# Masked cross-attention, causal self-attention and a top-8-of-64 expert layer

A Trainium2 kernel in raw Bass, and a series of changes to it. Each change is traced through the code, then its result is given.

The kernel runs cross-attention over the memory blocks that hold valid entries, then causal self-attention, then a router that picks 8 of 64 experts for each of 256 tokens. The experts are worked in 16 teams of 4, and `rounds` gives each team's trip count, 32 token slots per expert and round. Team weights go through `ring`, four slots of `store`: the sync queue fills all of them for teams 0 to 3, and later loads are split, with the second tail half of `down_proj` issued by the scalar engine. Each transfer raises `s_w[r]` by 16, the tensor engine waits on it before reading the slot, and `s_y`, raised by the last matmul of each round, releases the slot. Matmuls start and complete in program order, as the Trainium skill states under "TensorE: Matmul & The Clock Gate", so that increment covers every earlier matmul of the round.

## The inputs

The reference program's inputs, by name, type and shape:

~~~text
x: float32 [1, 256, 512]
ctx_2048: float32 [1, 4096, 512]
mask_BxS2_bk0: bool [1, 4096]
L0_attn_w_qkv: float32 [512, 1536]
L0_attn_w_out: float32 [512, 512]
L0_attn_q_gain: float32 [16]
L0_ffn_gate_w: float32 [512, 64]
L0_ffn_gate_proj_w: float32 [64, 512, 192]
L0_ffn_up_proj_w: float32 [64, 512, 192]
L0_ffn_down_proj_w: float32 [64, 192, 512]
~~~

## The kernel

This version passes the check below. Parts that the changes do not touch are left out, as marked.

~~~python
import numpy as np
import concourse.bass as bass
from concourse import mybir
from contextlib import ExitStack
F32 = mybir.dt.float32
BF16 = mybir.dt.bfloat16
F32R = mybir.dt.float32r
I32 = mybir.dt.int32
U8 = mybir.dt.uint8
ALU = mybir.AluOpType
ACT = mybir.ActivationFunctionType
AX = mybir.AxisListType
P = 128
TOK, D = 256, 512
TH = TOK // P
DC = D // P
MEM = 4096
GRP = 512
NG = MEM // GRP
KC = GRP // P
HEADS, HD = 16, 32
HG = 4
EXP_N, TOPK, INTER = 64, 8, 192
TEAM = 4
TEAMS = EXP_N // TEAM
BLK = P // TEAM
RING = 4
LAPS = TEAMS // RING
EARLY = 3
FIXED = EARLY * TEAM
LATE = TEAMS - EARLY
AHEAD = 20000
MAIN_I = P
TAIL_I = INTER - MAIN_I
EPS_LN, EPS_UNIT = 1e-5, 1e-6
XSCALE = float(1.0 / np.sqrt(np.float32(D)))
BIG = 1e30
LOWEST = -3.0e38
def perceiver(nc, x, ctxm, mask, w_qkv, w_out, q_gain, gate_w, gate_proj, up_proj, down_proj,
              rope_cs, out):
    es = ExitStack()
    with es:
        def sb(name, shape, dt=F32):
            return es.enter_context(nc.sbuf_tensor(name, shape, dt))
        def sem(name):
            return es.enter_context(nc.semaphore(name))
        psum = es.enter_context(nc.psum_tensor("psum", [P, 8, 512], F32))
        bank = [psum[:, i, :] for i in range(8)]
        ident = sb("ident", [P, P])
        ident_b = sb("ident_b", [P, P], BF16)
        causal_b = sb("causal_b", [P, 3, P], BF16)
        order_row = sb("order_row", [EXP_N, EXP_N])
        order_col = sb("order_col", [EXP_N, 1])
        turn_row = sb("turn_row", [EXP_N, EXP_N])
        warm = sb("warm", [1, 1])
        slot_no = sb("slot_no", [P, TOK // BLK, BLK])
        ones_b = sb("ones_b", [P, P], BF16)
        ones_f = sb("ones_f", [P, HD])
        later_b = sb("later_b", [P, TH, TOK], BF16)
        col_i = sb("col_i", [P, 1])
        row8 = sb("row8", [NG, NG])
        x_sb = sb("x_sb", [P, TH, D])
        xn = sb("xn", [P, TH, D])
        xnT = sb("xnT", [P, DC, TOK])
        stats = sb("stats", [P, TH, 6])
        meanvar = sb("meanvar", [P, TH, 2])
# ... lines 67 to 78 left out
        before = sb("before", [NG, 1])
        plan = sb("plan", [1, 16], I32)
        any_valid = sb("any_valid", [P, 1])
        GU_W = DC * INTER
        DOWN_AT = 2 * GU_W
        TAIL_AT = DOWN_AT + D
        SLOT_W = TAIL_AT + D // 2
        TEAM_W = TEAM * SLOT_W
# ... lines 87 to 89 left out
            def carve(shape, dt=F32):
                n = int(np.prod(shape[1:])) * (4 if dt == F32 else 2) // 4
                assert pos[0] + n <= end, (pos, n, end)
                a = store[:, pos[0]:pos[0] + n]
                pos[0] += n
                if dt != F32:
                    a = a.bitcast(dt)
                names = "abcd"[:len(shape) - 1]
                if len(names) > 1:
                    a = a.rearrange(f"p ({' '.join(names)}) -> p {' '.join(names)}",
                                    **{k: v for k, v in zip(names[:-1], shape[1:])})
                return a
            return carve
        ring = [store[:, r * TEAM_W:(r + 1) * TEAM_W].rearrange("p (e n) -> p e n", e=TEAM) for r in range(RING)]
        LAST = EARLY * TEAM_W
        END = RING * TEAM_W + 7168
# ... lines 106 to 161 left out
        a_scale = sb("a_scale", [P, TH])
        place_T = sb("place_T", [P, TOK], F32R)
        y_parts = sb("y_parts", [P, 2, D], F32R)
        w_slot = sb("w_slot", [P, 1])
# ... lines 166 to 172 left out
        s_max = sb("s_max", [P, 2, TH * 4])
        s_nmax = sb("s_nmax", [P, 2, TH * 4])
        logits = sb("logits", [P, TH, EXP_N])
        top8 = sb("top8", [P, TH, 8])
        cut = sb("cut", [P, TH, EXP_N])
        ntop = sb("ntop", [P, TH])
        rsum = sb("rsum", [P, TH])
        turns = sb("turns", [1, EXP_N], I32)
        cnt_i = sb("cnt_i", [1, TEAMS], I32)
        radix = sb("radix", [1, TEAMS])
        spare = sb("spare", [1, TEAMS])
        packs = sb("packs", [1, 2], I32)
        rounds = sb("rounds", [1, TEAMS], I32)
        s_x = sem("x_loaded")
        s_mask = sem("mask_loaded")
        s_const = sem("constants_ready")
        s_gpc = sem("gpsimd_chain")
        s_dve = sem("dve_chain")
        s_dvl = sem("dve_loop_chain")
        s_flag = sem("flags_ready")
        s_pos = sem("positions_ready")
# ... lines 194 to 243 left out
        s_ex = sem("router_exp_ready")
        s_ch = sem("chosen_ready")
        s_rw = sem("router_weights_ready")
        s_rank = sem("ranks_in_psum")
        s_num = sem("sizes_in_psum")
        s_flp = sem("tables_flipped_in_psum")
        s_flc = sem("tables_flipped")
        s_tnp = sem("tables_in_turn_order_in_psum")
        s_tn = sem("tables_in_turn_order")
        s_warm = sem("silu_table_in")
        s_pk0 = sem("first_pick_written")
        s_xp1 = sem("first_parts_ready")
        s_xr1 = sem("first_rest_ready")
        s_xp2 = sem("second_parts_ready")
        s_xp = sem("third_parts_ready")
        s_trn = sem("turn_table_ready")
        s_lst = sem("turn_lists_in_psum")
        s_cnt = sem("turns_and_rounds_ready")
        s_rk = sem("rank_table_ready")
        s_ap = sem("rank_less_slot_ready")
# ... lines 264 to 268 left out
        s_xgc = sem("gathered_ready")
        s_w = [sem(f"weights_loaded_{r}") for r in range(RING)]
        s_gu = sem("gate_up_in_psum")
        s_si = sem("silu_ready")
        s_h = sem("hidden_ready")
        s_htp = sem("hiddenT_in_psum")
        s_ht = sem("hiddenT_ready")
        s_y = sem("expert_out_in_psum")
        s_ws = sem("slot_weight_ready")
        s_yh = sem("weighted_out_first_part")
# ... lines 279 to 284 left out
        QK_BANKS = (6, 7, 0, 1)
        PT_BANKS = (6, 7, 0)
        class Chain:
            def __init__(self, eng, s, base=0):
                self.eng, self.s, self.base, self.n = eng, s, base, 0
            def step(self, ins, wait=True):
                self.n += 1
                ins.then_inc(self.s, 1)
                if wait:
                    self.wait()
            def wait(self):
                self.eng.wait_ge(self.s, self.base + self.n)
        ctx_rows = ctxm[0].rearrange("(g c p) d -> g p c d", g=NG, p=P)
        def tail_of(lane, e, half):
            cols = slice(half * (D // 2), (half + 1) * (D // 2))
            return (lane[half * TAIL_I:(half + 1) * TAIL_I, TAIL_AT:SLOT_W],
                    down_proj[bass.ds(e, 1), MAIN_I:, cols].rearrange("e r n -> (e r) n"))
        @block.sync
        def _(sp):
            sp.dma_start(mask_u8[:, :], mask[0].rearrange("(g n) -> g n", g=NG)).then_inc(s_mask, 16)
            sp.dma_start(x_sb[:, :, :], x[0].rearrange("(h p) d -> p h d", p=P)).then_inc(s_x, 16)
            sp.wait_ge(s_plan, 1)
            n = sp.value_load(plan[0:1, 15:16], min_val=1, max_val=NG // 2)
            with sp.Fori(0, n) as i:
                pair = [sp.value_load(plan[0:1, bass.ds(i * 2 + j, 1)], min_val=0, max_val=NG - 1) for j in range(2)]
                sp.wait_ge(s_o, 2 * i + 2)
                for j, g in enumerate(pair):
                    sp.dma_start(ctx[:, j], ctx_rows[g]).then_inc(s_ctx[j], 16)
            sp.dma_start(wqkv_sb, w_qkv.rearrange("(p c) n -> p c n", c=DC)).then_inc(s_wq, 16)
            sp.dma_start(wout_sb, w_out.rearrange("(c p) n -> p c n", c=DC)).then_inc(s_wo, 16)
            sp.dma_start(gate_sb[:, :, :], gate_w.rearrange("(p c) n -> p c n", c=DC)).then_inc(s_gw, 16)
            def team_of(q):
                return [sp.value_load(turns[0:1, bass.ds(q * TEAM + j, 1)], min_val=0, max_val=EXP_N - 1) for j in range(TEAM)]
            def load_team(team, r, tails=2):
                for j, e in enumerate(team):
                    lane = ring[r][:, j]
                    parts = [(lane[:, 0:GU_W], gate_proj[bass.ds(e, 1)].rearrange("e (p c) n -> p (e c n)", c=DC)),
                             (lane[:, GU_W:DOWN_AT], up_proj[bass.ds(e, 1)].rearrange("e (p c) n -> p (e c n)", c=DC)),
                             (lane[:, DOWN_AT:TAIL_AT], down_proj[bass.ds(e, 1), 0:MAIN_I].rearrange("e r n -> (e r) n"))]
                    for dst, src in parts + [tail_of(lane, e, half) for half in range(tails)]:
                        sp.dma_start(dst, src).then_inc(s_w[r], 16)
            for r in range(EARLY - 1):
                load_team(range(r * TEAM, (r + 1) * TEAM), r)
            sp.wait_ge(s_x1, 2)
            load_team(range((EARLY - 1) * TEAM, EARLY * TEAM), EARLY - 1)
            sp.wait_ge(s_op, 2)
            sp.wait_ge(s_cnt, 2)
            load_team(team_of(EARLY), EARLY)
            done = sp.alloc_register("sp_done")
            sp.reg_mov(done, 0)
            def reload(q, r):
                count = sp.value_load(rounds[0:1, bass.ds(q - RING, 1)], min_val=1, max_val=TOK // BLK)
                sp.reg_add(done, done, count)
                team = team_of(q)
                sp.wait_ge(s_y, sp.snap(done))
                load_team(team, r, tails=1)
            with sp.Fori(1, LAPS) as lap:
                for r in range(RING):
                    reload(lap * RING + r, r)
            for h in range(TH):
                sp.wait_ge(s_fin, h + 1)
                sp.dma_start(out[0, h * P:(h + 1) * P, :], x_sb[:, h]).then_inc(s_out, 16)
            sp.wait_ge(s_out, 32)
        def inverse_root(dve, ch, y, v, t):
            yi, vi = y.bitcast(I32), v.bitcast(I32)
            ch.step(dve.tensor_scalar(yi, vi, 1, None, ALU.logical_shift_right))
            ch.step(dve.tensor_scalar(yi, yi, -1.0, float(0x5F3759DF), ALU.mult, ALU.add))
            for _ in range(3):
                ch.step(dve.tensor_tensor(t, y, y, ALU.mult))
                ch.step(dve.scalar_tensor_tensor(t, t, -0.5, v, ALU.mult, ALU.mult))
                ch.step(dve.scalar_tensor_tensor(y, t, 1.5, y, ALU.add, ALU.mult))
        def rotate(eng, ch, h, src, dst, parts):
            cos = cs_sb[:, h, 0, :].unsqueeze(1).to_broadcast([P, HEADS // 2, HD // 2])
            sin = cs_sb[:, h, 1, :].unsqueeze(1).to_broadcast([P, HEADS // 2, HD // 2])
            pairs, out = (t.rearrange("p (a d) -> p a d", d=2 * HD) for t in (src, dst))
            t1, t2 = pairs[:, :, 0:HD // 2], pairs[:, :, HD // 2:HD]
            bits = [parts[:, n].rearrange("p (a d) -> p a d", d=HD // 2) for n in range(4)]
            for bit, t, f in zip(bits, (t1, t2, t1, t2), (cos, sin, sin, cos)):
                ch.step(eng.tensor_tensor(bit, t, f, ALU.mult), wait=False)
            ch.wait()
            ch.step(eng.tensor_tensor(out[:, :, 0:HD // 2], bits[0], bits[1], ALU.subtract), wait=False)
            return eng.tensor_tensor(out[:, :, HD // 2:HD], bits[2], bits[3], ALU.add)
# ... lines 367 to 379 left out
        def transpose_half(pe, b, h):
            for c in range(DC):
                last = pe.transpose(bank[b][:, c * P:(c + 1) * P], xn[:, h, c::DC], ident[:, :])
            last.then_inc(s_xnt, 1)
        def half_of_xnT(h):
            return xnT[:, :, h * P:(h + 1) * P]
        def chunks(b):
            return bank[b].rearrange("p (c t) -> p c t", c=DC)
        @block.gpsimd
        def _(pool):
# ... lines 390 to 397 left out
            pool.affine_select(out=later_b[:, :, :], in_=later_b[:, :, :], compare_op=ALU.is_gt, fill=0.0,
                               base=0, pattern=[[-P, TH], [1, TOK]], channel_multiplier=-1).then_inc(s_const, 1)
            pool.iota(col_i[:, :], pattern=[[0, 1]], base=0, channel_multiplier=1,
                      allow_small_or_imprecise_dtypes=True).then_inc(s_const, 1)
# ... lines 402 to 443 left out
            pool.wait_ge(s_rw, 1)
            pool.wait_ge(s_cnt, 2)
            step = pool.alloc_register("pool_step")
            pool.reg_mov(step, 0)
            def rounds_of(q, table):
                count = pool.value_load(rounds[0:1, bass.ds(q, 1)], min_val=1, max_val=TOK // BLK)
                cols = bass.ds(q * TEAM, TEAM)
                def over_slots(t):
                    return t[:, :, cols].unsqueeze(3).to_broadcast([P, TH, TEAM, BLK])
                with pool.Fori(0, count) as r:
                    v = pool.snap(step)
                    slots = slot_no[:, bass.ds(r, 1), :].unsqueeze(1).to_broadcast([P, TH, TEAM, BLK])
                    pool.wait_ge(s_pk, v + 1)
                    pool.tensor_tensor(apart, over_slots(table[:, 1]), slots, ALU.subtract).then_inc(s_ap, 1)
                    pool.wait_ge(s_pk, v + 2)
                    pool.wait_ge(s_mtp, v + 1)
                    pool.tensor_tensor(mix_t, pick_t, over_slots(table[:, 0]), ALU.mult).then_inc(s_mx, 1)
                    pool.reg_add(step, step, 1)
            with pool.Fori(0, EARLY) as q:
                rounds_of(q, rw_rank)
            pool.wait_ge(s_tn, 1)
            with pool.Fori(EARLY, TEAMS) as q:
                rounds_of(q, turned)
            pool.wait_ge(s_pk, pool.snap(step) + 1)
            pool.tensor_tensor(apart, apart, apart, ALU.subtract).then_inc(s_ap, 1)
        @block.vector
        def _(dve):
            ch = Chain(dve, s_dve)
            for q in range(TEAMS // 2):
                ch.step(dve.memset(radix[:, q::TEAMS // 2], float(8 ** q)), wait=False)
            dve.memset(place_T[:, :].bitcast(F32), 0.0).then_inc(s_mt, 1)
            dve.memset(y_parts[:, :, :].bitcast(F32), 0.0).then_inc(s_yl, 1)
            for h in range(TH):
                dve.memset(bank[4 + 2 * h], 0.0).then_inc(s_o, 1)
            ch.step(dve.memset(o_acc, 0.0), wait=False)
            ch.step(dve.memset(alpha[:, :], 0.0), wait=False)
            ch.step(dve.memset(l_run[:, :], 0.0), wait=False)
            ch.step(dve.memset(m_run[:, :], LOWEST), wait=False)
            dve.wait_ge(s_const, 4)
            ch.step(dve.tensor_copy(col_b[:, :], col_i[0:EXP_N, :]), wait=False)
            dve.wait_ge(s_mask, 16)
            dve.tensor_reduce(flag_b[:, :], mask_u8[:, :], AX.X, ALU.max).then_inc(s_flag, 1)
            dve.wait_ge(s_flag, 1)
            ch.step(dve.tensor_copy(flag[:, :], flag_b[:, :]), wait=False)
            ch.step(dve.tensor_scalar(bias8[:, :], mask_u8[:, :], 1.0, BIG, ALU.subtract, ALU.mult))
            dve.wait_ge(s_pos, 1)
            ch.step(dve.tensor_scalar(after[:, :], col_i[0:NG, :], bank[2][0:NG, 1:2], bank[2][0:NG, 0:1], ALU.add, ALU.subtract))
            ch.step(dve.tensor_scalar(before[:, :], bank[2][0:NG, 0:1], after[:, :], flag[:, :], ALU.subtract, ALU.mult))
            dve.tensor_scalar(pick_b[:, :], row8[:, :], after[:, :], before[:, :], ALU.subtract, ALU.is_equal).then_inc(s_pick, 1)
# ... lines 493 to 495 left out
            half_n = plan[0:1, 15:16]
            ch.step(dve.tensor_scalar(half_n, bank[2][0:1, 1:2], 1.0, None, ALU.add))
            ch.step(dve.tensor_scalar(half_n, half_n, 1, None, ALU.arith_shift_right))
            ch.step(dve.tensor_scalar(half_n, half_n, 1.0, None, ALU.max))
# ... lines 500 to 508 left out
            STEPS = 13
            with dve.Fori(0, n) as i:
                lc = Chain(dve, s_dvl, base=i * STEPS)
                for h in range(TH):
                    dve.wait_ge(s_o, 2 * i + h + 1)
                    dve.scalar_tensor_tensor(o_acc[:, h], o_acc[:, h], alpha[:, h:h + 1], bank[4 + 2 * h],
                                             ALU.mult, ALU.add).then_inc(s_oc, 1)
                for j in range(2):
                    dve.tensor_scalar(bias_g[:, j], bias8[:, :], pick[:, bass.ds(2 * i + j, 1)], None,
                                      ALU.mult).then_inc(s_bias, 1)
                def copy_ctxT(j):
                    for c in (1, 3):
                        dve.wait_ge(s_t, 2 * DC * i + DC * j + c + 1)
                        dve.tensor_copy(ctxT[:, j, c], bank[c]).then_inc(s_td, 1)
                def first_max(h):
                    hs = slice(h, h + 1)
                    dve.wait_ge(s_s, 4 * i + h + 1)
                    lc.step(dve.tensor_reduce(m_grp[:, 0, hs], bank[4 + 2 * h], AX.X, ALU.max))
                    lc.step(dve.tensor_tensor(m_low[:, hs], m_run[:, hs], m_grp[:, 0, hs], ALU.max), wait=False)
                def second_max(h):
                    hs = slice(h, h + 1)
                    dve.wait_ge(s_s, 4 * i + 2 + h + 1)
                    lc.step(dve.tensor_reduce(m_grp[:, 1, hs], bank[5 + 2 * h], AX.X, ALU.max))
                    dve.tensor_scalar(nbias[:, hs], m_grp[:, 1, hs], m_low[:, hs], -XSCALE, ALU.max, ALU.mult).then_inc(s_nb, 1)
                    lc.step(dve.tensor_tensor(m_new[:, hs], m_low[:, hs], m_grp[:, 1, hs], ALU.max))
                    dve.tensor_tensor(m_diff[:, hs], m_run[:, hs], m_new[:, hs], ALU.subtract).then_inc(s_md, 1)
                def copy_probsT(h):
                    dve.wait_ge(s_pt, 4 * i + 2 * h + 2)
                    dve.tensor_copy(probsT[:, h, 1], bank[2 * h + 1].rearrange("p (k t) -> p k t", k=KC)).then_inc(s_ptd, 1)
# ... lines 538 to 555 left out
            for h in range(TH):
                ch.step(dve.scalar_tensor_tensor(x_sb[:, h], o_acc[:, h], a_scale[:, h:h + 1], x_sb[:, h],
                                                 ALU.mult, ALU.add), wait=False)
            ch.wait()
            for h in range(TH):
                dve.wait_ge(s_o, 2 * n + h + 1)
                dve.scalar_tensor_tensor(x_sb[:, h], bank[4 + 2 * h], o_scale[:, h:h + 1], x_sb[:, h],
                                         ALU.mult, ALU.add).then_inc(s_x1, 1)
                dve.wait_ge(s_x1, h + 1)
                half_norm(dve, ch, h)
# ... lines 566 to 587 left out
            def row_max(u):
                g, p = u // 2, u % 2
                b, banks, heads = g % 2, slice(2 + 2 * p, 4 + 2 * p), slice(2 * p, 2 * p + 2)
                top = s_max[:, b].rearrange("p (h r) -> p h r", h=TH)
                dve.wait_ge(s_sc, u + 1)
                ch.step(dve.tensor_reduce(top[:, 1, heads], psum[:, banks, 0:2 * P], AX.X, ALU.max), wait=False)
                ch.step(dve.tensor_reduce(top[:, 0, heads], psum[:, banks, 2 * P:3 * P], AX.X, ALU.max))
                dve.tensor_tensor(s_nmax[:, b].rearrange("p (h r) -> p h r", h=TH)[:, :, heads], top[:, :, heads],
                                  q_neg[:, :, 4 * g + 2 * p:4 * g + 2 * p + 2], ALU.mult).then_inc(s_nm, 1)
            row_max(0)
            row_max(1)
            for g in range(HG):
# ... lines 600 to 608 left out
                ch.step(dve.reciprocal(y_inv, bank[1][:, TOK:2 * TOK]))
                dve.tensor_tensor(xnT[:, g, :], bank[1][:, 0:TOK], y_inv, ALU.mult).then_inc(s_yn, 1)
            for h in range(TH):
                dve.wait_ge(s_op, h + 1)
                dve.tensor_tensor(x_sb[:, h], x_sb[:, h], bank[4 + h], ALU.add).then_inc(s_x2, 1)
                dve.wait_ge(s_x2, h + 1)
                half_norm(dve, ch, h)
# ... lines 616 to 619 left out
            for h in range(TH):
                dve.wait_ge(s_lg, h + 1)
                ch.step(dve.tensor_copy(logits[:, h], bank[h][:, 0:EXP_N]))
                ch.step(dve.max(top8[:, h], logits[:, h]))
                dve.tensor_scalar(ntop[:, h:h + 1], top8[:, h, 0:1], -1.0, None, ALU.mult).then_inc(s_tv, 1)
                ch.step(dve.match_replace(cut[:, h], top8[:, h], logits[:, h], LOWEST))
                dve.tensor_tensor(chosen_b[:, h], cut[:, h], logits[:, h], ALU.not_equal).then_inc(s_ch, 1)
            dve.wait_ge(s_ch, 2)
            dve.wait_ge(s_ex, 2)
            ch.step(dve.tensor_tensor(rexp, rexp, chosen_b, ALU.mult))
            ch.step(dve.tensor_reduce(rsum[:, :], rexp, AX.X, ALU.add))
            ch.step(dve.reciprocal(rsum[:, :], rsum[:, :]))
            dve.tensor_tensor(rw, rexp, rsum[:, :].unsqueeze(2).to_broadcast([P, TH, EXP_N]), ALU.mult).then_inc(s_rw, 1)
            dve.wait_ge(s_rank, 1)
            dve.scalar_tensor_tensor(rank, bank[2][:, 0:TH * EXP_N].rearrange("p (h e) -> p h e", h=TH), 1.0,
                                     chosen_b, ALU.add, ALU.mult).then_inc(s_rk, 1)
            dve.wait_ge(s_tables, 11)
            dve.wait_ge(s_rk, 1)
            dve.tensor_tensor(pick_0, rank[:, :, 0:TEAM].unsqueeze(3).to_broadcast([P, TH, TEAM, BLK]),
                              slot_no[:, 0:1, :].unsqueeze(1).to_broadcast([P, TH, TEAM, BLK]), ALU.is_equal).then_inc(s_pk0, 1)
            dve.wait_ge(s_num, 1)
            n_col, n_row = bank[3][0:EXP_N, 0:1], bank[3][0:EXP_N, EXP_N:2 * EXP_N]
            ch.step(dve.tensor_scalar(size_key[0:EXP_N], n_col, float(EXP_N), order_col[:, :], ALU.mult, ALU.add), wait=False)
            ch.step(dve.scalar_tensor_tensor(size_keys[0:EXP_N], n_row, float(EXP_N), order_row[:, :], ALU.mult, ALU.add), wait=False)
            ch.step(dve.tensor_copy(size[0:EXP_N], n_col))
            ch.step(dve.tensor_scalar(larger[0:EXP_N], size_keys[0:EXP_N], size_key[0:EXP_N], None, ALU.is_gt))
            ch.step(dve.tensor_reduce(place[0:EXP_N], larger[0:EXP_N], AX.X, ALU.add))
            dve.tensor_scalar(turn[0:EXP_N], turn_row[:, :], place[0:EXP_N], None, ALU.is_equal).then_inc(s_trn, 1)
            dve.wait_ge(s_lst, 1)
            lists = bank[1][0:1, 0:2 * EXP_N]
            ch.step(dve.tensor_reduce(cnt_i[:, :], lists[:, EXP_N:].rearrange("p (q e) -> p q e", e=TEAM), AX.X, ALU.max))
            ch.step(dve.tensor_scalar(cnt_i[:, :], cnt_i[:, :], float(BLK - 1), None, ALU.add))
            ch.step(dve.tensor_scalar(cnt_i[:, :], cnt_i[:, :], BLK.bit_length() - 1, None, ALU.arith_shift_right))
            dve.tensor_scalar(rounds[:, :], cnt_i[:, :], 1.0, None, ALU.max).then_inc(s_cnt, 1)
            dve.tensor_copy(turns[:, :], lists[:, 0:EXP_N]).then_inc(s_cnt, 1)
            dve.wait_ge(s_cnt, 2)
            ch.step(dve.scalar_tensor_tensor(spare[:, :], rounds[:, :], -1.0, radix[:, :], ALU.add, ALU.mult))
            ch.step(dve.tensor_reduce(radix[:, 0:2], spare[:, :].rearrange("p (w q) -> p w q", w=2), AX.X, ALU.add))
            dve.tensor_copy(packs[:, :], radix[:, 0:2]).then_inc(s_cnt, 1)
            def write_pick():
                dve.tensor_scalar(pick_t, apart, 0.0, None, ALU.is_equal).then_inc(s_pk, 1)
            dve.wait_ge(s_cnt, 2)
            dve.wait_ge(s_ap, 1)
            write_pick()
            step = dve.alloc_register("dve_step")
            dve.reg_mov(step, 0)
            with dve.Fori(0, TEAMS) as q:
                count = dve.value_load(rounds[0:1, bass.ds(q, 1)], min_val=1, max_val=TOK // BLK)
                with dve.Fori(0, count):
                    v = dve.snap(step)
                    dve.wait_ge(s_ap, v + 2)
                    dve.wait_ge(s_xg, v + 1)
                    dve.wait_ge(s_mx, v + 1)
                    write_pick()
                    dve.wait_ge(s_si, v + 1)
                    dve.tensor_tensor(hid[:, 0:MAIN_I], silu[:, 0:MAIN_I], bank[0][:, INTER:INTER + MAIN_I], ALU.mult)
                    dve.tensor_tensor(hid_tails, silu[:, MAIN_I:].unsqueeze(1).to_broadcast([P, 2, TAIL_I]),
                                      bank[0][:, INTER + MAIN_I:2 * INTER].unsqueeze(1).to_broadcast([P, 2, TAIL_I]),
                                      ALU.mult).then_inc(s_h, 1)
                    dve.wait_ge(s_htp, v + 1)
                    dve.tensor_copy(hidT, bank[1][:, 0:2 * P].rearrange("p (k s) -> p k s", k=2)).then_inc(s_ht, 1)
                    dve.wait_ge(s_mtp, v + 2)
                    dve.tensor_reduce(w_slot[:, :], bank[2][:, 0:TOK], AX.X, ALU.add).then_inc(s_ws, 1)
                    dve.wait_ge(s_y, v + 1)
                    dve.tensor_scalar(place_T[:, :], bank[2][:, 0:TOK], 0.0, None, ALU.not_equal).then_inc(s_mt, 1)
                    dve.wait_ge(s_yh, v + 1)
                    dve.scalar_tensor_tensor(y_parts[:, 1], y_whole, w_slot[:, :], y_parts[:, 0], ALU.mult, ALU.subtract).then_inc(s_yl, 1)
                    dve.reg_add(step, step, 1)
            for h in range(TH):
                dve.wait_ge(s_mm, h + 1)
                dve.tensor_tensor(x_sb[:, h], x_sb[:, h], bank[4 + h], ALU.add).then_inc(s_fin, 1)
        @block.scalar
        def _(act):
# ... lines 693 to 699 left out
                def copy_ctxT(j):
                    for c in (0, 2):
                        act.wait_ge(s_t, 2 * DC * i + DC * j + c + 1)
                        act.activation(ctxT[:, j, c], bank[c], ACT.Copy).then_inc(s_ta, 1)
                def exps(h):
                    act.wait_ge(s_nb, 2 * i + h + 1)
                    for j in range(2):
                        act.activation(probs[:, h, j], bank[4 + 2 * h + j], ACT.Exp, bias=nbias[:, h:h + 1], scale=XSCALE,
                                       accum_out=r_sum[:, h, j:j + 1]).then_inc(s_p, 1)
                def decay(h):
                    act.wait_ge(s_md, 2 * i + h + 1)
                    act.activation(alpha[:, h:h + 1], m_diff[:, h:h + 1], ACT.Exp, scale=XSCALE).then_inc(s_al, 1)
                def copy_probsT(h):
                    act.wait_ge(s_pt, 4 * i + 2 * h + 1)
                    act.activation(probsT[:, h, 0], bank[2 * h].rearrange("p (k t) -> p k t", k=KC), ACT.Copy).then_inc(s_pta, 1)
# ... lines 715 to 736 left out
            def self_exp(u):
                g, p = u // 2, u % 2
                b = g % 2
                act.wait_ge(s_nm, u + 1)
                if g >= 2:
                    act.wait_ge(s_spt, 3 * (g - 1))
                for r in (2 * p, 2 * p + 1):
                    for half, cols in ((1, slice(0, 2 * P)), (0, slice(2 * P, 3 * P))):
                        act.activation(s_probs[:, b, r, cols], bank[2 + r][:, cols], ACT.Exp,
                                       bias=s_nmax[:, b, 4 * half + r:4 * half + r + 1],
                                       scale=head_r[:, half, 4 * g + r:4 * g + r + 1]).then_inc(s_e, 1)
            self_exp(0)
            self_exp(1)
# ... lines 750 to 766 left out
            for h in range(TH):
                act.wait_ge(s_tv, h + 1)
                act.activation(rexp[:, h], logits[:, h], ACT.Exp, bias=ntop[:, h:h + 1]).then_inc(s_ex, 1)
            def copy_gathered():
                act.activation(xs, bank[3].rearrange("p (c s) -> p c s", c=DC), ACT.Copy).then_inc(s_xgc, 1)
            act.wait_ge(s_flp, 1)
            act.activation(flipped[0:EXP_N], bank[7][0:EXP_N, :].rearrange("p (a h t) -> p a h t", a=2, h=TH), ACT.Copy).then_inc(s_flc, 1)
            act.wait_ge(s_xg, 1)
            copy_gathered()
            act.wait_ge(s_tnp, 1)
            act.activation(turned, bank[6][:, 0:4 * EXP_N].rearrange("p (a h e) -> p a h e", a=2, h=TH), ACT.Copy).then_inc(s_tn, 1)
            act.wait_ge(s_cnt, 2)
            step = act.alloc_register("act_step")
            act.reg_mov(step, 0)
            act.activation(warm[:, :], ntop[0:1, 0:1], ACT.Silu).then_inc(s_warm, 1)
            def rounds_of(q):
                count = act.value_load(rounds[0:1, bass.ds(q, 1)], min_val=1, max_val=TOK // BLK)
                with act.Fori(0, count):
                    v = act.snap(step)
                    act.wait_ge(s_gu, v + 1)
                    act.activation(silu, bank[0][:, 0:INTER], ACT.Silu).then_inc(s_si, 1)
                    act.wait_ge(s_xg, v + 2)
                    copy_gathered()
                    act.wait_ge(s_y, v + 1)
                    act.wait_ge(s_ws, v + 1)
                    act.activation(y_parts[:, 0], y_whole, ACT.Copy, scale=w_slot[:, :]).then_inc(s_yh, 1)
                    act.reg_add(step, step, 1)
            rounds_of(0)
            with act.Fori(1, LAPS) as lap:
                for r in range(RING):
                    act.wait_ge(s_y, act.snap(step))
                    for j in range(TEAM):
                        e = act.value_load(turns[0:1, bass.ds((lap * RING + r) * TEAM + j, 1)], min_val=0, max_val=EXP_N - 1)
                        dst, src = tail_of(ring[r][:, j], e, 1)
                        act.dma_start(dst, src).then_inc(s_w[r], 16)
                    rounds_of(lap * RING + r - EARLY)
            with act.Fori(TEAMS - EARLY, TEAMS) as q:
                rounds_of(q)
        @block.tensor
        def _(pe):
            pe.wait_ge(s_const, 4)
            pe.wait_ge(s_flag, 1)
            pe.matmul(bank[2][0:NG, 0:1], later_b[0:NG, 0, 0:NG], flag_b[:, :], start=True, stop=True)
            pe.matmul(bank[2][:, 1:2], ones_b[0:NG, :], flag_b[:, :], start=True, stop=True).then_inc(s_pos, 1)
            pe.wait_ge(s_pick, 1)
            pe.matmul(bank[3][0:1, 0:NG], col_b[0:NG, :], pick_b[:, :], start=True, stop=True).then_inc(s_list, 1)
            for h in range(TH):
                pe.wait_ge(s_xn, h + 1)
                transpose_half(pe, 5 + 2 * h, h)
            pe.wait_ge(s_plan, 1)
            n = pe.value_load(plan[0:1, 15:16], min_val=1, max_val=NG // 2)
            pe.wait_ge(s_xna, 1)
            with pe.Fori(0, n) as i:
                def transpose_ctx(j):
                    pe.wait_ge(s_ctx[j], 16 * (i + 1))
                    for c in range(DC):
                        for k in range(KC):
                            last = pe.transpose(bank[c][:, k * P:(k + 1) * P], ctx[:, j, k, c::DC], ident[:, :])
                        last.then_inc(s_t, 1)
                def scores(j, h):
                    b = bank[4 + 2 * h + j]
                    pe.matmul(b, ones_b[0:NG, :], bias_g[:, j], start=True, stop=False)
                    for c in range(DC):
                        if h == 0:
                            pe.wait_ge(s_td if c % 2 else s_ta, 4 * i + 2 * j + c // 2 + 1)
                        last = pe.matmul(b, xnT[:, c, h * P:(h + 1) * P], ctxT[:, j, c], start=False, stop=(c == DC - 1))
                    last.then_inc(s_s, 1)
                def transpose_probs(h, j):
                    pe.wait_ge(s_p, 4 * i + 2 * h + j + 1)
                    for k in range(KC):
                        last = pe.transpose(bank[2 * h + j][:, k * P:(k + 1) * P], probs[:, h, j, k * P:(k + 1) * P], ident[:, :])
                    last.then_inc(s_pt, 1)
                def read_out(h, j):
                    pe.wait_ge(s_ptd if j else s_pta, 2 * i + h + 1)
                    for k in range(KC):
                        last = pe.matmul(bank[4 + 2 * h], probsT[:, h, j, k], ctx[:, j, k],
                                         start=(j == 0 and k == 0), stop=(j == 1 and k == KC - 1))
                    if j:
                        last.then_inc(s_o, 1)
# ... lines 846 to 863 left out
            def project(h, j):
                for c in range(DC):
                    last = pe.matmul(bank[3 * h + j], xnT[:, c, h * P:(h + 1) * P], wqkv_sb[:, c, j * D:(j + 1) * D],
                                     start=(c == 0), stop=(c == DC - 1))
                last.then_inc(s_qkv, 1)
# ... lines 869 to 879 left out
            def transpose_heads(h):
                pe.wait_ge(s_rotq, h + 1)
                pe.wait_ge(s_rotk, h + 1)
                for g in range(HG):
                    for j in range(2):
                        last = pe.transpose(bank[QK_BANKS[g]][:, j * TOK + h * P:j * TOK + (h + 1) * P],
                                            qk_n[:, h, j * D + g * P:j * D + (g + 1) * P], ident[:, :])
                    if h:
                        last.then_inc(s_qkp, 1)
# ... lines 889 to 913 left out
            def transpose_self(u):
                g, p = u // 2, u % 2
                if g and p == 0:
                    pe.wait_ge(s_spa, 2 * g)
                    pe.wait_ge(s_spd, g)
                for r in (2 * p, 2 * p + 1):
                    pe.wait_ge(s_e, 8 * g + 2 * r + 2)
                    for j in range(3):
                        last = pe.transpose(bank[PT_BANKS[j]][:, r * P:(r + 1) * P],
                                            s_probs[:, g % 2, r, j * P:(j + 1) * P], ident[:, :])
                        if r == 3:
                            last.then_inc(s_spt, 1)
# ... lines 926 to 965 left out
            def mix(start=False, stop=False):
                for h in range(TH):
                    for part in range(2):
                        last = pe.matmul(bank[4 + h], place_T[:, h * P:(h + 1) * P], y_parts[:, part],
                                         start=start and part == 0, stop=stop and part == 1)
                    if stop:
                        last.then_inc(s_mm, 1)
# ... lines 973 to 981 left out
            for dst, left, right in ((bank[3][0:EXP_N, EXP_N:2 * EXP_N], lambda h: ones_b[:, 0:EXP_N], lambda h: chosen_b[:, h]),
                                     (bank[3][0:EXP_N, 0:1], lambda h: chosen_b[:, h], lambda h: ones_b[:, 0:1])):
                for h in range(TH):
                    last = pe.matmul(dst, left(h), right(h), start=(h == 0), stop=(h == TH - 1))
            last.then_inc(s_num, 1)
            for a, ready in ((0, s_rw), (1, s_rk)):
# ... lines 988 to 991 left out
            def gather(chosen_slots):
                for c in range(DC):
                    for k, (part, h) in enumerate((part, h) for part in range(3) for h in range(TH)):
                        last = pe.matmul(bank[3][:, c * P:(c + 1) * P],
                                         xparts[:, h, part, c, :], chosen_slots[:, h], start=(k == 0), stop=(k == 3 * TH - 1))
                last.then_inc(s_xg, 1)
# ... lines 998 to 1000 left out
            gather(pick_0)
            pe.matmul(bank[1][0:1, 0:EXP_N], col_i[0:EXP_N, :], turn[0:EXP_N], start=True, stop=True)
            pe.matmul(bank[1][0:1, EXP_N:2 * EXP_N], size[0:EXP_N], turn[0:EXP_N], start=True, stop=True).then_inc(s_lst, 1)
            pe.wait_ge(s_flc, 1)
            for a in range(2):
                for h in range(TH):
                    at = (a * TH + h) * EXP_N
                    last = pe.matmul(bank[6][:, at:at + EXP_N], flipped[0:EXP_N, a, h], turn[0:EXP_N], start=True, stop=True)
            last.then_inc(s_tnp, 1)
            pe.wait_ge(s_cnt, 3)
            word = [pe.value_load(packs[0:1, w:w + 1], min_val=0, max_val=8 ** (TEAMS // 2) - 1) for w in range(2)]
            step = pe.alloc_register("pe_step")
            pe.reg_mov(step, 0)
            left = pe.alloc_register("pe_counts_left")
            def team_rounds(r, loads):
                count = pe.snap((pe.snap(left) & 7) + 1, min_val=1, max_val=TOK // BLK)
                with pe.Fori(0, count):
                    v = pe.snap(step)
                    pe.wait_ge(s_w[r], 16 * 5 * TEAM * loads)
                    pe.wait_ge(s_xgc, v + 1)
                    for c in range(DC):
                        for e in range(TEAM):
                            quarter = slice(e * BLK, (e + 1) * BLK)
                            w = ring[r][:, e, 0:DOWN_AT].rearrange("p (g c n) -> p g c n", g=2, c=DC)
                            last = pe.matmul(bank[0][quarter, 0:2 * INTER], xs[:, c, quarter], w[:, :, c, :],
                                             start=(c == 0), stop=(c == DC - 1))
                    last.then_inc(s_gu, 1)
                    pe.wait_ge(s_pk, v + 3)
                    gather(pick_t)
                    pe.wait_ge(s_mx, v + 1)
                    pe.wait_ge(s_mt, v + 1)
                    for h in range(TH):
                        last = pe.transpose(bank[2][:, h * P:(h + 1) * P], mix_t[:, h].rearrange("p e s -> p (e s)"), ident[:, :])
                    last.then_inc(s_mtp, 1)
                    pe.wait_ge(s_h, v + 1)
                    for k in range(2):
                        last = pe.transpose(bank[1][:, k * P:(k + 1) * P], hid[:, k * P:(k + 1) * P], ident[:, :])
                    last.then_inc(s_htp, 1)
                    pe.wait_ge(s_yl, v + 1)
                    mix()
                    pe.wait_ge(s_ht, v + 1)
                    for k in range(2):
                        for half in range(2):
                            for e in range(TEAM):
                                quarter = slice(e * BLK, (e + 1) * BLK)
                                rows = slice(0, P) if k == 0 else slice(half * TAIL_I, (half + 1) * TAIL_I)
                                at = TAIL_AT if k else DOWN_AT + half * (D // 2)
                                last = pe.matmul(y_half[half][quarter, :], hidT[rows, k, quarter],
                                                 ring[r][rows, e, at:at + D // 2], start=(k == 0), stop=(k == 1))
                    last.then_inc(s_y, 1)
                    pe.reg_add(step, step, 1)
                pe.reg_mov(left, pe.snap(left) >> 3)
            for w in range(2):
                pe.reg_mov(left, word[w])
                with pe.Fori(w * LAPS // 2, (w + 1) * LAPS // 2) as lap:
                    for r in range(RING):
                        team_rounds(r, lap + 1)
            pe.wait_ge(s_yl, pe.snap(step) + 1)
            pe.wait_ge(s_mt, pe.snap(step) + 1)
            mix(stop=True)
_INS = ['x', 'ctx_2048', 'mask_BxS2_bk0', 'L0_attn_w_qkv', 'L0_attn_w_out', 'L0_attn_q_gain', 'L0_ffn_gate_w',
        'L0_ffn_gate_proj_w', 'L0_ffn_up_proj_w', 'L0_ffn_down_proj_w']
def kernel(**inputs):
    import numpy as _np
    import concourse.bacc as _bacc
    from concourse import mybir as _mybir
    from concourse.bass_utils import run_bass_kernel_spmd as _run
    nc = _bacc.Bacc("TRN2", target_bir_lowering=False, num_devices=1)
    arrays, args = {}, []
    for name in _INS:
        a = _np.ascontiguousarray(inputs[name])
        arrays[f"in_{name}_dram"] = a
        args.append(nc.dram_tensor(f"in_{name}_dram", a.shape, _mybir.dt.from_np(a.dtype), kind="ExternalInput").ap())
    inv_freq = _np.float32(10000.0) ** (-_np.arange(HD // 2, dtype=_np.float32) / _np.float32(HD // 2))
    theta = _np.arange(TOK, dtype=_np.float32)[:, None] * inv_freq[None, :]
    arrays["rope_dram"] = _np.stack([_np.cos(theta), _np.sin(theta)], axis=1).astype(_np.float32)
    args.append(nc.dram_tensor("rope_dram", (TOK, 2, HD // 2), _mybir.dt.float32, kind="ExternalInput").ap())
    args.append(nc.dram_tensor("out_0_dram", (1, TOK, D), _mybir.dt.float32, kind="ExternalOutput").ap())
    perceiver(nc, *args)
    r = _run(nc, [arrays], core_ids=[0])
    return r.results[0]["out_0_dram"]
~~~

## The check

Each version is built for the chip and then run in the instruction-level simulator with its race detector on. The run must end, and the outputs must be finite and agree with the reference within bounds. A version can fail by a data race (a PSUM bank conflict among them), a semaphore race, a deadlock, NaN or inf, wrong values, a read of memory that it has not written, or a refusal by the build. The simulator fills memory that was never written with NaN and refuses most reads of bytes that still belong to an earlier tile.

## Change 1, to the kernel above

~~~diff
--- before.py
+++ after.py
@@ -1007,16 +1007,14 @@
                     at = (a * TH + h) * EXP_N
                     last = pe.matmul(bank[6][:, at:at + EXP_N], flipped[0:EXP_N, a, h], turn[0:EXP_N], start=True, stop=True)
             last.then_inc(s_tnp, 1)
-            pe.wait_ge(s_cnt, 3)
-            word = [pe.value_load(packs[0:1, w:w + 1], min_val=0, max_val=8 ** (TEAMS // 2) - 1) for w in range(2)]
+            pe.wait_ge(s_cnt, 2)
             step = pe.alloc_register("pe_step")
             pe.reg_mov(step, 0)
-            left = pe.alloc_register("pe_counts_left")
-            def team_rounds(r, loads):
-                count = pe.snap((pe.snap(left) & 7) + 1, min_val=1, max_val=TOK // BLK)
+            def team_rounds(q, r, loads):
+                pe.wait_ge(s_w[r], 16 * 5 * TEAM * loads)
+                count = pe.value_load(rounds[0:1, bass.ds(q, 1)], min_val=1, max_val=TOK // BLK)
                 with pe.Fori(0, count):
                     v = pe.snap(step)
-                    pe.wait_ge(s_w[r], 16 * 5 * TEAM * loads)
                     pe.wait_ge(s_xgc, v + 1)
                     for c in range(DC):
                         for e in range(TEAM):
@@ -1049,12 +1047,9 @@
                                                  ring[r][rows, e, at:at + D // 2], start=(k == 0), stop=(k == 1))
                     last.then_inc(s_y, 1)
                     pe.reg_add(step, step, 1)
-                pe.reg_mov(left, pe.snap(left) >> 3)
-            for w in range(2):
-                pe.reg_mov(left, word[w])
-                with pe.Fori(w * LAPS // 2, (w + 1) * LAPS // 2) as lap:
-                    for r in range(RING):
-                        team_rounds(r, lap + 1)
+            with pe.Fori(0, LAPS) as lap:
+                for r in range(RING):
+                    team_rounds(lap * RING + r, r, lap + 1)
             pe.wait_ge(s_yl, pe.snap(step) + 1)
             pe.wait_ge(s_mt, pe.snap(step) + 1)
             mix(stop=True)
~~~

The tensor engine now reads each team's round count from `rounds` instead of unpacking it from `packs`, starts after `s_cnt` reaches 2, and waits on `s_w[r]` once per team. Two things are to be checked: whether `rounds` is completely written once `s_cnt` has reached 2, and whether one wait on `s_w[r]` ahead of the `pe.Fori(0, count)` loop covers every read of `ring[r]` in that team's rounds.

`dve.tensor_scalar(rounds[:, :], ...)` carries the first increment of `s_cnt` and `dve.tensor_copy(turns[:, :], ...)` the second. The third, on the copy into `packs`, stands behind the vector engine's own `dve.wait_ge(s_cnt, 2)`. A count of 2 is therefore made of the first two completions, and `rounds` is whole at `pe.wait_ge(s_cnt, 2)`. The index `lap * RING + r` runs from 0 to 15, the 16 entries of `rounds`, each loaded with the bounds that the other engines use.

One load of a slot is 5 transfers for each of 4 experts at 16 each, 320 in all. In a reload the sync queue gives 256 of it and the scalar engine 64. The next load of slot `r`, for team q+4, is issued by `reload` only after `s_y` reaches `done`, the rounds of teams 0 to q. The scalar engine's `act.wait_ge(s_y, act.snap(step))` has the same total at that pass. `s_y` rises once per round, on the round's last matmul. The value 320 * `loads` thus means a complete load, and the slot stays unchanged through team q's last round.

Verdict: it passes the check.

Result: the version passed the check.

## Change 2, to the kernel above

~~~diff
--- before.py
+++ after.py
@@ -1016,7 +1016,6 @@
                 count = pe.snap((pe.snap(left) & 7) + 1, min_val=1, max_val=TOK // BLK)
                 with pe.Fori(0, count):
                     v = pe.snap(step)
-                    pe.wait_ge(s_w[r], 16 * 5 * TEAM * loads)
                     pe.wait_ge(s_xgc, v + 1)
                     for c in range(DC):
                         for e in range(TEAM):
~~~

The tensor engine no longer waits on `s_w[r]` at the start of each round in `team_rounds`. Two things are to be checked: whether the remaining waits put the gate and up matmuls into `bank[0]` behind the transfers that fill `ring[r]`, and whether the matmuls into `y_half` read down rows and tails that have landed for the current team.

Ahead of the first gate and up matmul, in lap 0 with `r` 0, stand `pe.wait_ge(s_cnt, 3)` and `pe.wait_ge(s_xgc, v + 1)`. `s_cnt` is raised by the vector engine's writes of `rounds`, `turns` and `packs`. `s_xgc` is raised by `copy_gathered`, which copies `bank[3]` after `gather(pick_0)` has raised `s_xg`. These are signals of the routing and the gather. The gate rows of lane 0 come by `sp.dma_start(dst, src).then_inc(s_w[r], 16)`, and their arrival shows in `s_w[0]`, not in these.

The Trainium skill's page "DMA: Bandwidth & Descriptors" makes the full completion increment the sign that data has landed. The first matmul into `bank[0]` reads the `c` 0 columns of lane 0's gate and up parts, with nothing required of `s_w[0]`, so it races with the very first gate transfer into that slot.

The matmuls into `y_half` wait on `s_ht`, which follows the copy of `hidT` out of `bank[1]`, and so are not tied to the down rows or tails either. They come later in the same round, so the read for `bank[0]` is met first. In later laps the same gap lets a team use its slot's previous experts.

Verdict: it fails with a data race.

Result: the version failed with a data race.

~~~text
RaceCondition: Single-core race (core 0)
READ(store) without proper synchronization with prior op WRITE(store) that updates weights_loaded_0 to 16, but this READ only waited on weights_loaded_0 >= 0. The prior op is SDMA packets on HWDGE queue of SP (qSPDynamicHW) engines 0,1,2,3,4,5,6,7,8,9,10,11,12,13,14,15 (#7 on engine 0).
Prior Instruction I-117 :  SP DMACopy out=[dt.float32@store_set:[[44032, 128], [1, 768]]] in=[dt.float32@in_L0_ffn_gate_proj_w_dram_set:[[768, 128], [1, 768]]] queue=qSPDynamicHW mode=Copy oob_is_err=True cce_op=AluOpType.bypass single_packet=False ant_dge_precooked=True  update:S[weights_loaded_0]+=16
[cut]
~~~

## Change 3, to the kernel above

~~~diff
--- before.py
+++ after.py
@@ -1013,10 +1013,10 @@
             pe.reg_mov(step, 0)
             left = pe.alloc_register("pe_counts_left")
             def team_rounds(r, loads):
+                pe.wait_ge(s_w[r], 16 * 5 * TEAM * loads)
                 count = pe.snap((pe.snap(left) & 7) + 1, min_val=1, max_val=TOK // BLK)
                 with pe.Fori(0, count):
                     v = pe.snap(step)
-                    pe.wait_ge(s_w[r], 16 * 5 * TEAM * loads)
                     pe.wait_ge(s_xgc, v + 1)
                     for c in range(DC):
                         for e in range(TEAM):
~~~

The tensor engine's wait on `s_w[r]` moves from inside the round loop of `team_rounds` to just before it, so that it runs once per team. Two things are to be checked: whether no transfer writes `ring[r]` between the first and last round of a team, and whether the transfers that raise `s_w[r]` to the awaited value can all be issued while the tensor engine stands at that wait.

`s_y` rises once per round, on the last matmul that reads the slot. For team q in slot `r`, the next load belongs to team q+4. The sync queue's `reload` waits for `done`, the rounds of teams 0 to q. The scalar engine reaches that pass after `rounds_of(0)` and one call per earlier pass, so its `step` also totals teams 0 to q. Both writers stay out until team q's last round has finished, and the awaited 320 * `loads` is the same number for all its rounds.

At the wait for teams 0 to 3, the tensor engine has passed `s_cnt` 3. The vector engine waits for `s_x1` 2 and `s_op` 2 before it raises `s_cnt`, so the sync queue's waits for these loads are met.

For q from 4, rounds through team q-1 have raised `s_y`, which exceeds `done`. In team q-1's first round v, `pe.wait_ge(s_yl, v + 1)` required the vector engine's round v-1, hence the scalar engine's `s_yh` for team q-2. Its tails for team q precede `rounds_of(q-3)`, so they are already issued.

Verdict: it passes the check.

Result: the version passed the check.
